# Mamba chunk step: moving the B evacuation and the inter-chunk scaling from the Vector engine to the Scalar engine, and masking C·B in place in PSUM

A Trainium2 kernel in raw Bass, reviewed for correctness before it was run.

## The reference

~~~python
import numpy as np
import jax
import jax.numpy as jnp
def _softmax(x, axis=-1):
    return jax.nn.softmax(x, axis=axis)
def _gelu(x):
    return jax.nn.gelu(x, approximate=True)
def _silu(x):
    return jax.nn.silu(x)
def _sigmoid(x):
    return jax.nn.sigmoid(x)
def _layernorm(x, axis=-1, eps=1e-05):
    m = jnp.mean(x, axis=axis, keepdims=True)
    v = jnp.var(x, axis=axis, keepdims=True)
    return (x - m) / jnp.sqrt(v + eps)
def _scatter_add(tgt, idx, src, axis=0):
    return tgt.at[idx].add(src)
def _segment_sum(src, seg, n):
    return jax.ops.segment_sum(src, seg, n)
kernel_name = 'mk_sandwich_d2_jaxref_r8_024935'
def setup_inputs(seed: int=0):
    np.random.seed(seed)
    _w = jnp.asarray
    def _L0_attn_setup():
        import jax, jax.numpy as jnp
        import numpy as np
        import math
        B, L, D, H = (32, 64, 512, 32)
        HD = D // H
        key = jax.random.key(seed)
        ks = jax.random.split(key, 9)
        s = 1.0 / math.sqrt(D)
        return {'x': jax.random.normal(ks[0], (B, L, D), jnp.float32), 'Wq': jax.random.normal(ks[1], (D, D), jnp.float32) * s, 'bq': jax.random.normal(ks[2], (D,), jnp.float32) * s, 'Wk': jax.random.normal(ks[3], (D, D), jnp.float32) * s, 'bk': jax.random.normal(ks[4], (D,), jnp.float32) * s, 'Wv': jax.random.normal(ks[5], (D, D), jnp.float32) * s, 'bv': jax.random.normal(ks[6], (D,), jnp.float32) * s, 'Wo': jax.random.normal(ks[7], (D, D), jnp.float32) * s, 'bo': jax.random.normal(ks[8], (D,), jnp.float32) * s}
    _L0_attn_in = _L0_attn_setup()
    def _L0_ffn_setup():
        import jax, jax.numpy as jnp
        import numpy as np
        B, S, H, I, R = (4, 32, 512, 1792, 4)
        def _anemll_linear(x, w, su, sv):
            w_eff = w * (su @ sv)
            return jnp.einsum('bsh,oh->bso', x, w_eff)
        key = jax.random.key(seed)
        ks = jax.random.split(key, 10)
        sd = 0.02
        return {'x': jax.random.normal(ks[0], (B, S, H), dtype=jnp.float32), 'gate_w': jax.random.normal(ks[1], (I, H), dtype=jnp.float32) * sd, 'gate_su': jax.random.normal(ks[2], (I, R), dtype=jnp.float32) * 0.5, 'gate_sv': jax.random.normal(ks[3], (R, H), dtype=jnp.float32) * 0.5, 'up_w': jax.random.normal(ks[4], (I, H), dtype=jnp.float32) * sd, 'up_su': jax.random.normal(ks[5], (I, R), dtype=jnp.float32) * 0.5, 'up_sv': jax.random.normal(ks[6], (R, H), dtype=jnp.float32) * 0.5, 'down_w': jax.random.normal(ks[7], (H, I), dtype=jnp.float32) * sd, 'down_su': jax.random.normal(ks[8], (H, R), dtype=jnp.float32) * 0.5, 'down_sv': jax.random.normal(ks[9], (R, I), dtype=jnp.float32) * 0.5}
    _L0_ffn_in = _L0_ffn_setup()
    def _L1_attn_setup():
        import jax, jax.numpy as jnp
        import numpy as np
        from jax import lax
        H = 64
        P = 64
        N = 128
        G = 8
        K = 4
        D_MODEL = 512
        I = H * P
        GN = G * N
        CONV_DIM = I + 2 * GN
        PROJ = I + CONV_DIM + H
        EPS = 1e-05
        GROUP_SIZE = I // G
        def _reference_tuple_inner(hidden_states, in_proj_w, conv_weight, conv_bias, dt_bias, A_log, D, norm_weight, out_proj_w):
            B, L, _ = hidden_states.shape
            proj = jnp.einsum('bld,pd->blp', hidden_states, in_proj_w)
            gate = proj[..., :I]
            hbc = proj[..., I:I + CONV_DIM]
            dt = proj[..., -H:]
            pad = jnp.pad(hbc, ((0, 0), (K - 1, 0), (0, 0)))
            conv = conv_bias
            for k in range(K):
                conv = conv + pad[:, k:k + L, :] * conv_weight[:, k]
            xBC = jax.nn.silu(conv)
            x = xBC[..., :I].reshape(B, L, H, P)
            Bm = xBC[..., I:I + GN].reshape(B, L, G, N)
            Cm = xBC[..., I + GN:].reshape(B, L, G, N)
            hpg = H // G
            B_h = jnp.repeat(Bm, hpg, axis=2)
            C_h = jnp.repeat(Cm, hpg, axis=2)
            dt_p = jax.nn.softplus(dt + dt_bias)
            A = -jnp.exp(A_log)
            dA = jnp.exp(dt_p * A)
            dtx = dt_p[..., None] * x
            def step(state, inp):
                dA_t, dtx_t, B_t, C_t = inp
                state = state * dA_t[..., None, None] + dtx_t[..., None] * B_t[:, :, None, :]
                y_t = jnp.einsum('bhpn,bhn->bhp', state, C_t)
                return (state, y_t)
            xs = (jnp.moveaxis(dA, 1, 0), jnp.moveaxis(dtx, 1, 0), jnp.moveaxis(B_h, 1, 0), jnp.moveaxis(C_h, 1, 0))
            state0 = jnp.zeros((B, H, P, N), jnp.float32)
            final_state, ys = lax.scan(step, state0, xs)
            y = jnp.moveaxis(ys, 0, 1) + x * D[None, None, :, None]
            y = y.reshape(B, L, I)
            yg = y.reshape(B, L, G, GROUP_SIZE)
            var = jnp.mean(yg * yg, axis=-1, keepdims=True)
            yn = (yg * lax.rsqrt(var + EPS)).reshape(B, L, I) * norm_weight
            yn = yn * jax.nn.silu(gate)
            out = jnp.einsum('bli,di->bld', yn, out_proj_w)
            conv_state_new = jnp.moveaxis(hbc[:, L - (K - 1):, :], 1, 2)
            return (out, conv_state_new, final_state)
        key = jax.random.key(seed)
        ks = jax.random.split(key, 6)
        B, L = (2, 256)
        s = 0.02
        return {'hidden_states': jax.random.normal(ks[0], (B, L, D_MODEL), jnp.float32), 'in_proj_w': jax.random.normal(ks[1], (PROJ, D_MODEL), jnp.float32) * s, 'conv_weight': jax.random.normal(ks[2], (CONV_DIM, K), jnp.float32) * s, 'conv_bias': jnp.zeros((CONV_DIM,), jnp.float32), 'dt_bias': jnp.ones((H,), jnp.float32), 'A_log': jnp.log(jnp.arange(1, H + 1, dtype=jnp.float32)), 'D': jnp.ones((H,), jnp.float32), 'norm_weight': jnp.ones((I,), jnp.float32), 'out_proj_w': jax.random.normal(ks[3], (D_MODEL, I), jnp.float32) * s}
    _L1_attn_in = _L1_attn_setup()
    def _L1_ffn_setup():
        import jax, jax.numpy as jnp
        import numpy as np
        H = 512
        I = 1376
        B, S = (2, 256)
        key = jax.random.key(seed)
        k1, k2, k3 = jax.random.split(key, 3)
        x = jax.random.normal(k1, (B, S, H), dtype=jnp.float32)
        w_gate_up = jax.random.normal(k2, (2 * I, H), dtype=jnp.float32) * 0.02
        w_down = jax.random.normal(k3, (H, I), dtype=jnp.float32) * 0.02
        return {'x': x, 'w_gate_up': w_gate_up, 'w_down': w_down}
    _L1_ffn_in = _L1_ffn_setup()
    _d = {'L0_attn_x': _L0_attn_in['x'], 'L0_attn_Wq': _L0_attn_in['Wq'], 'L0_attn_bq': _L0_attn_in['bq'], 'L0_attn_Wk': _L0_attn_in['Wk'], 'L0_attn_bk': _L0_attn_in['bk'], 'L0_attn_Wv': _L0_attn_in['Wv'], 'L0_attn_bv': _L0_attn_in['bv'], 'L0_attn_Wo': _L0_attn_in['Wo'], 'L0_attn_bo': _L0_attn_in['bo'], 'L0_ffn_gate_w': _L0_ffn_in['gate_w'], 'L0_ffn_gate_su': _L0_ffn_in['gate_su'], 'L0_ffn_gate_sv': _L0_ffn_in['gate_sv'], 'L0_ffn_up_w': _L0_ffn_in['up_w'], 'L0_ffn_up_su': _L0_ffn_in['up_su'], 'L0_ffn_up_sv': _L0_ffn_in['up_sv'], 'L0_ffn_down_w': _L0_ffn_in['down_w'], 'L0_ffn_down_su': _L0_ffn_in['down_su'], 'L0_ffn_down_sv': _L0_ffn_in['down_sv'], 'L1_attn_in_proj_w': _L1_attn_in['in_proj_w'], 'L1_attn_conv_weight': _L1_attn_in['conv_weight'], 'L1_attn_conv_bias': _L1_attn_in['conv_bias'], 'L1_attn_dt_bias': _L1_attn_in['dt_bias'], 'L1_attn_A_log': _L1_attn_in['A_log'], 'L1_attn_D': _L1_attn_in['D'], 'L1_attn_norm_weight': _L1_attn_in['norm_weight'], 'L1_attn_out_proj_w': _L1_attn_in['out_proj_w'], 'L1_ffn_w_gate_up': _L1_ffn_in['w_gate_up'], 'L1_ffn_w_down': _L1_ffn_in['w_down']}
    _x0 = _d['L0_attn_x']
    _d['L0_attn_x'] = jax.random.normal(jax.random.fold_in(jax.random.key(seed), 1), (2, 1024, 512), dtype=_x0.dtype)
    del _x0
    return _d
def reference(L0_attn_x, L0_attn_Wq, L0_attn_bq, L0_attn_Wk, L0_attn_bk, L0_attn_Wv, L0_attn_bv, L0_attn_Wo, L0_attn_bo, L0_ffn_gate_w, L0_ffn_gate_su, L0_ffn_gate_sv, L0_ffn_up_w, L0_ffn_up_su, L0_ffn_up_sv, L0_ffn_down_w, L0_ffn_down_su, L0_ffn_down_sv, L1_attn_in_proj_w, L1_attn_conv_weight, L1_attn_conv_bias, L1_attn_dt_bias, L1_attn_A_log, L1_attn_D, L1_attn_norm_weight, L1_attn_out_proj_w, L1_ffn_w_gate_up, L1_ffn_w_down):
    def _L0_attn_ref(x, Wq, bq, Wk, bk, Wv, bv, Wo, bo):
        import jax, jax.numpy as jnp
        import numpy as np
        import math
        B, L, D, H = (32, 64, 512, 32)
        HD = D // H
        b, l, d = x.shape
        h, hd = (H, HD)
        q = (x @ Wq.T + bq).reshape(b, l, h, hd).transpose(0, 2, 1, 3)
        k = (x @ Wk.T + bk).reshape(b, l, h, hd).transpose(0, 2, 1, 3)
        v = (x @ Wv.T + bv).reshape(b, l, h, hd).transpose(0, 2, 1, 3)
        scores = jnp.einsum('bhqd,bhkd->bhqk', q, k) / math.sqrt(hd)
        causal = jnp.tril(jnp.ones((l, l), bool))
        scores = jnp.where(causal, scores, -jnp.inf)
        att = jax.nn.softmax(scores, axis=-1)
        out = jnp.einsum('bhqk,bhkd->bhqd', att, v)
        out = out.transpose(0, 2, 1, 3).reshape(b, l, d)
        return out @ Wo.T + bo
    def _L0_ffn_ref(x, gate_w, gate_su, gate_sv, up_w, up_su, up_sv, down_w, down_su, down_sv):
        import jax, jax.numpy as jnp
        import numpy as np
        B, S, H, I, R = (4, 32, 512, 1792, 4)
        def _anemll_linear(x, w, su, sv):
            w_eff = w * (su @ sv)
            return jnp.einsum('bsh,oh->bso', x, w_eff)
        a = _anemll_linear(x, gate_w, gate_su, gate_sv)
        b = _anemll_linear(x, up_w, up_su, up_sv)
        d = jax.nn.silu(a) * b
        return _anemll_linear(d, down_w, down_su, down_sv)
    def _L1_attn_ref(hidden_states, in_proj_w, conv_weight, conv_bias, dt_bias, A_log, D, norm_weight, out_proj_w):
        import jax, jax.numpy as jnp
        import numpy as np
        from jax import lax
        H = 64
        P = 64
        N = 128
        G = 8
        K = 4
        D_MODEL = 512
        I = H * P
        GN = G * N
        CONV_DIM = I + 2 * GN
        PROJ = I + CONV_DIM + H
        EPS = 1e-05
        GROUP_SIZE = I // G
        def _reference_tuple_inner(hidden_states, in_proj_w, conv_weight, conv_bias, dt_bias, A_log, D, norm_weight, out_proj_w):
            B, L, _ = hidden_states.shape
            proj = jnp.einsum('bld,pd->blp', hidden_states, in_proj_w)
            gate = proj[..., :I]
            hbc = proj[..., I:I + CONV_DIM]
            dt = proj[..., -H:]
            pad = jnp.pad(hbc, ((0, 0), (K - 1, 0), (0, 0)))
            conv = conv_bias
            for k in range(K):
                conv = conv + pad[:, k:k + L, :] * conv_weight[:, k]
            xBC = jax.nn.silu(conv)
            x = xBC[..., :I].reshape(B, L, H, P)
            Bm = xBC[..., I:I + GN].reshape(B, L, G, N)
            Cm = xBC[..., I + GN:].reshape(B, L, G, N)
            hpg = H // G
            B_h = jnp.repeat(Bm, hpg, axis=2)
            C_h = jnp.repeat(Cm, hpg, axis=2)
            dt_p = jax.nn.softplus(dt + dt_bias)
            A = -jnp.exp(A_log)
            dA = jnp.exp(dt_p * A)
            dtx = dt_p[..., None] * x
            def step(state, inp):
                dA_t, dtx_t, B_t, C_t = inp
                state = state * dA_t[..., None, None] + dtx_t[..., None] * B_t[:, :, None, :]
                y_t = jnp.einsum('bhpn,bhn->bhp', state, C_t)
                return (state, y_t)
            xs = (jnp.moveaxis(dA, 1, 0), jnp.moveaxis(dtx, 1, 0), jnp.moveaxis(B_h, 1, 0), jnp.moveaxis(C_h, 1, 0))
            state0 = jnp.zeros((B, H, P, N), jnp.float32)
            final_state, ys = lax.scan(step, state0, xs)
            y = jnp.moveaxis(ys, 0, 1) + x * D[None, None, :, None]
            y = y.reshape(B, L, I)
            yg = y.reshape(B, L, G, GROUP_SIZE)
            var = jnp.mean(yg * yg, axis=-1, keepdims=True)
            yn = (yg * lax.rsqrt(var + EPS)).reshape(B, L, I) * norm_weight
            yn = yn * jax.nn.silu(gate)
            out = jnp.einsum('bli,di->bld', yn, out_proj_w)
            conv_state_new = jnp.moveaxis(hbc[:, L - (K - 1):, :], 1, 2)
            return (out, conv_state_new, final_state)
        return _reference_tuple_inner(hidden_states, in_proj_w, conv_weight, conv_bias, dt_bias, A_log, D, norm_weight, out_proj_w)[0]
    def _L1_ffn_ref(x, w_gate_up, w_down):
        import jax, jax.numpy as jnp
        import numpy as np
        H = 512
        I = 1376
        B, S = (2, 256)
        gate_up = jnp.einsum('bsh,oh->bso', x, w_gate_up)
        d = gate_up.shape[-1] // 2
        h = jax.nn.silu(gate_up[..., :d]) * gate_up[..., d:]
        return jnp.einsum('bsi,hi->bsh', h, w_down)
    x = L0_attn_x
    x = x + _layernorm(_L0_attn_ref(_layernorm(x, axis=-1), L0_attn_Wq, L0_attn_bq, L0_attn_Wk, L0_attn_bk, L0_attn_Wv, L0_attn_bv, L0_attn_Wo, L0_attn_bo), axis=-1)
    x = x + _layernorm(_L0_ffn_ref(_layernorm(x, axis=-1), L0_ffn_gate_w, L0_ffn_gate_su, L0_ffn_gate_sv, L0_ffn_up_w, L0_ffn_up_su, L0_ffn_up_sv, L0_ffn_down_w, L0_ffn_down_su, L0_ffn_down_sv), axis=-1)
    x = x + _layernorm(_L1_attn_ref(_layernorm(x, axis=-1), L1_attn_in_proj_w, L1_attn_conv_weight, L1_attn_conv_bias, L1_attn_dt_bias, L1_attn_A_log, L1_attn_D, L1_attn_norm_weight, L1_attn_out_proj_w), axis=-1)
    x = x + _layernorm(_L1_ffn_ref(_layernorm(x, axis=-1), L1_ffn_w_gate_up, L1_ffn_w_down), axis=-1)
    return x
_drawn_inputs = setup_inputs
def setup_inputs(seed=0):
    import zlib
    import numpy as np
    out = dict(_drawn_inputs(seed))
    spreads = {'L1_attn_conv_bias': (0.0, 0.1),
     'L1_attn_dt_bias': (1.0, 0.2),
     'L1_attn_D': (1.0, 0.2),
     'L1_attn_norm_weight': (1.0, 0.2)}
    factors = {}
    for name, (base, spread) in spreads.items():
        noise = np.random.default_rng([zlib.crc32(name.encode()), seed]).standard_normal(out[name].shape)
        drawn = base * np.exp(spread * noise) if base else spread * noise
        out[name] = jnp.asarray(drawn.astype(out[name].dtype))
    for name, factor in factors.items():
        out[name] = (out[name] * factor).astype(out[name].dtype)
    return out
~~~

## The kernel before

This version passed the check below.

Parts that the change does not touch are left out, as marked.

~~~python
from contextlib import ExitStack
import concourse.bass as bass
from concourse import mybir
ALU = mybir.AluOpType
ACT = mybir.ActivationFunctionType
AX = mybir.AxisListType
F32 = mybir.dt.float32
F32R = mybir.dt.float32r
BF16 = mybir.dt.bfloat16
B, L, D = 2, 1024, 512
P = 128
TT = L // P
KT = D // P
HALF = 512
EPS = 1e-5
NEG = -1e30
AH, HD = 32, 16
QUAD = 4
NQ = AH // QUAD
VW = HD + 1
ROWS = 3 * HD
NF0 = 1792 // P
NF1 = (1376 + P - 1) // P
RANK = 4
MH, MP, MN, MG, MK = 64, 64, 128, 8, 4
HPG = MH // MG
GI = HPG * MP
XT = GI // P
CT = XT + 2
UNITS = 2 * MG
CPH = HALF // P
PROJ_AT = [(0, 1), (2,), (3, 4), (5,)]
SPLIT_AT = {1: (0, 1), 2: (2,), 3: (3, 4), 4: (5,)}
W_PER_G = CT + KT + XT
PROJ_PER_B = 2 * CT * MG
START = 1
ATT, PROJ, FFN0, STEPS_DT, MAMBA, FFN1, PHASES = range(7)
POST, PRE = range(2)
def build(nc, x, w_attn, qk_bias, bv, bo, w_ffn0, lr0, lr0_const, w_ffn1,
          w_mamba, w_dt, conv_par, dt_bias, a_log, d_skip, out):
    ctx = ExitStack()
    with ctx:
        def sb(name, shape, dt=F32, stack=ctx):
            return stack.enter_context(nc.sbuf_tensor(name, shape, dt))
        def sem(name):
            return ctx.enter_context(nc.semaphore(name))
        banks = ctx.enter_context(nc.psum_tensor("banks", [P, 8, HALF], F32))
        bank = [banks[:, i, :] for i in range(8)]
        X = sb("X", [P, TT, D])
        Y = sb("Y", [P, TT, D])
# ... lines 51 to 67 left out
        with ExitStack() as s:
            V = sb("V", [P, TT, AH, VW], stack=s)
# ... lines 70 to 110 left out
        with ExitStack() as s:
            EC, WE, ED, DTH, AHI, ALO = range(6)
            tab = sb("tab", [P, 6, TT, MH], stack=s)
            d_half = sb("d_half", [P, MH], stack=s)
            with ExitStack() as s2:
# ... lines 116 to 122 left out
                cpar = sb("cpar", [P, CT * (MK + 1) + XT], stack=s2)
                gt = sb("gt", [P, 6, TT, HPG], stack=s2)
                gd = sb("gd", [P, 2, HPG], stack=s2)
                xbc = [sb(f"xbc{i}", [P, CT, HALF], stack=s2) for i in range(2)]
                carry = sb("carry", [P, CT, MK - 1], stack=s2)
                conv = [sb(f"conv{i}", [P, HALF], stack=s2) for i in range(2)]
                with ExitStack() as s3:
                    wdt_raw = sb("wdt_raw", [P, KT, MH], stack=s3)
                    wdt_hi = sb("wdt_hi", [P, KT, MH], F32R, stack=s3)
                    wdt_lo = sb("wdt_lo", [P, KT, MH], F32R, stack=s3)
                    dtb = sb("dtb", [P, MH], stack=s3)
                    alog = sb("alog", [P, MH], stack=s3)
                    neg_a = sb("neg_a", [P, MH], stack=s3)
                    dsk = sb("dsk", [P, MH], stack=s3)
                    dt_turned = sb("dt_turned", [MH, L], stack=s3)
                    dt_in = sb("dt_in", [P, TT, MH], stack=s3)
                    dt_abs = sb("dt_abs", [P, TT, MH], stack=s3)
                    dt_sp = sb("dt_sp", [P, TT, MH], stack=s3)
                    a_all = sb("a_all", [P, TT, MH], stack=s3)
                    a_r = sb("a_r", [P, TT, MH], F32R, stack=s3)
                x_tm = sb("x_tm", [P, GI], stack=s2)
                b_tm = sb("b_tm", [P, MN], stack=s2)
                cb = sb("cb", [P, P], stack=s2)
                au_hi = sb("au_hi", [P, HPG, P], F32R, stack=s2)
                au_lo = sb("au_lo", [P, HPG, P], F32R, stack=s2)
                decay = sb("decay", [P, HPG, P], stack=s2)
                xdt = sb("xdt", [P, GI], stack=s2)
                xw = sb("xw", [P, GI], stack=s2)
                xd = sb("xd", [P, GI], stack=s2)
                state = sb("state", [P, GI], stack=s2)
                g_th = sb("g_th", [P, GI], stack=s2)
                yv = sb("yv", [P, GI], stack=s2)
                ss = sb("ss", [P, 1], stack=s2)
                rg = sb("rg", [P, 1], stack=s2)
                yn = sb("yn", [P, GI], stack=s2)
                yt_hi = sb("yt_hi", [P, XT, P], F32R, stack=s2)
                yt_lo = sb("yt_lo", [P, XT, P], F32R, stack=s2)
        consts_ready = sem("consts_ready")
        phase_end = sem("phase_end")
        held_waits = sem("held_waits")
        x_in = [sem("x_in0"), sem("x_in1")]
        out_done = [sem("out_done0"), sem("out_done1")]
        var_ready, rstd_ready = [sem("post_var"), sem("pre_var")], [sem("post_rstd"), sem("pre_rstd")]
        y_normed, x_added = sem("y_normed"), sem("x_added")
# ... lines 167 to 178 left out
        exp_done = [sem("exp_done0"), sem("exp_done1")]
        masked = [sem("masked0"), sem("masked1")]
        pv_done, ot_ready, o_zero = sem("pv_done"), sem("ot_ready"), sem("o_zero")
        F = [{n: sem(f"{n}_{i}") for n in (
# ... lines 183 to 189 left out
        m_hi, m_split, cpar_in = sem("m_hi"), sem("m_split"), sem("cpar_in")
        gt_ready, m_zero = sem("gt_ready"), sem("m_zero")
        proj_done, gate_done = sem("proj_done"), sem("gate_done")
        pre_ready, conv_ready, cth_ready, xbc_ready = (
            sem(n) for n in ("pre_ready", "conv_ready", "cth_ready", "xbc_ready"))
        gate_th, gate_used = sem("gate_th"), sem("gate_used")
        xtr_done, x_tm_ready = sem("xtr_done"), sem("x_tm_ready")
        bc_done, bc_ready = sem("bc_done"), sem("bc_ready")
        au_ready, d_done, decay_ready, m_ready = (sem(n) for n in ("au_ready", "d_done", "decay_ready", "m_ready"))
        pool_x = sem("pool_x")
        inter_done, inter_used, intra_done, y_ready = (
            sem(n) for n in ("inter_done", "inter_used", "intra_done", "y_ready"))
        ss_ready, rg_ready, yn_ready = sem("ss_ready"), sem("rg_ready"), sem("yn_ready")
        yt_done, yt_hi_ready, yt_ready, mo_done, mo_used = (
            sem(n) for n in ("yt_done", "yt_hi_ready", "yt_ready", "mo_done", "mo_used"))
        st_mm, state_ready, state_dec = sem("st_mm"), sem("state_ready"), sem("state_dec")
        started = [*out_done, phase_end, *exp_done, ot_ready, mt_in, gate_used, gate_done, yn_ready, yt_ready, x_tm_ready,
                   bc_ready, d_done, decay_ready, pool_x, inter_done, inter_used, intra_done, y_ready, ss_ready,
                   mo_done, mo_used, st_mm]
        block = ctx.enter_context(nc.Block())
        def held(eng, semaphore, value):
# ... lines 211 to 216 left out
        STEPS = [(s, j) for s in range(2) for j in range(CPH * (s + 1))]
        PIECES = [(h, i, s, min((i + 1) * P - s * HALF, HALF), s == i // CPH)
                  for h in range(QUAD) for i in range(TT) for s in range(i // CPH + 1)]
        NS, NP = len(STEPS), len(PIECES)
        RING = 4 * (NQ // 2) + TT + NQ * (NP + 3)
        RING_BANKS = (4, 5, 7)
        STACKED = 16 * 6 * QUAD
        AHEAD = 6
# ... lines 225 to 259 left out
        ORDER = list(attention_order())
# ... lines 261 to 395 left out
        def _(pe):
# ... lines 397 to 487 left out
            with pe.Fori(0, B) as b:
# ... lines 489 to 492 left out
                for what, *arg in ORDER:
# ... lines 494 to 548 left out
                    elif what == "values":
# ... lines 550 to 555 left out
                        for p in range(2):
                            if j * P >= s * HALF:
                                pe.wait_ge(masked[p], b * (NQ * TT) + (t * TT + j + 1))
                            else:
                                pe.wait_ge(exp_done[p], START + it + 1)
# ... lines 561 to 648 left out
                def m_group(g, first, last):
                    uses = m_uses(last)
                    at = 0
                    for c in range(TT):
                        it = (b * MG + g) * TT + c
                        s, ck = c // CPH, slice(c % CPH * P, (c % CPH + 1) * P)
                        start = first and c == 0
                        if c % CPH == 0:
# ... lines 657 to 662 left out
                        pe.wait_ge(mo_used, START + (it if start else it - 1))
                        pe.wait_ge(bc_ready, START + it)
                        pe.transpose(bank[3][:, 0:P], xbc[s][:, XT, ck], ident[:])
                        pe.matmul(bank[3][:, P:2 * P], xbc[s][:, XT, ck], xbc[s][:, XT + 1, ck],
                                  start=True, stop=True, skip_group_check=True).then_inc(bc_done, 1)
                        if not start:
                            decays(it)
# ... lines 670 to 692 left out
                        tokens(bank[at % 2][:], c, wg_hi, wg_lo).then_inc(gate_done, 1)
                        at += 1
                        pe.wait_ge(state_ready, it + 1)
                        if c == 0:
                            pe.wait_ge(inter_used, START + it)
                        pe.matmul(bank[6][:], xbc[s][:, XT + 1, ck], state[:], start=True, stop=True
                                  ).then_inc(inter_done, 1)
                        pe.wait_ge(m_ready, it + 1)
                        pe.wait_ge(pool_x, START + it + 1)
                        pe.wait_ge(ss_ready, START + it)
                        for h in range(HPG):
                            r = pe.matmul(bank[7][:, h * MP:(h + 1) * MP], decay[:, h, :], xdt[:, h * MP:(h + 1) * MP],
                                          start=True, stop=True, skip_group_check=True)
                        r.then_inc(intra_done, 1)
                        if not start:
                            if c == 1:
                                pe.wait_ge(m_split, b * (MG * W_PER_G) + g * W_PER_G + W_PER_G)
                            pe.wait_ge(bc_ready, START + it + 1)
                            project_out(it - 1)
                        if c < TT - 1:
                            pe.wait_ge(inter_used, START + it + 1)
                            pe.matmul(bank[6][:], b_tm[:], xw[:], start=True, stop=True).then_inc(st_mm, 1)
                for ft in range(CT):
                    if ft >= 2:
                        pe.wait_ge(conv_ready, b * PROJ_PER_B + ft - 1)
                    project(0, 0, ft)
                    if ft == 1:
                        decay_sums()
                        leave(pe, b, STEPS_DT)
                pe.wait_ge(dt_exp, b * 3 + 3)
                enter(pe, b, MAMBA)
                m_group(0, True, False)
                with pe.Fori(1, MG - 1) as g:
                    m_group(g, False, False)
                m_group(MG - 1, False, True)
                turn_out((b + 1) * (MG * TT) - 1)
                project_out((b + 1) * (MG * TT) - 1)
                leave(pe, b, MAMBA)
                norm_turn(b * 4 + 3)
                enter(pe, b, FFN1)
                ffn(b, 1, NF1, False)
                leave(pe, b, FFN1)
        @block.scalar
        def _(act):
# ... lines 737 to 739 left out
            def normed_y(e):
                for i in range(TT):
                    if i % CPH == 0:
                        act.wait_ge(rstd_ready[POST], e * 2 + i // CPH + 1)
                    act.activation(Y[:, i, :], Y[:, i, :], ACT.Identity, scale=rstd[:, POST, i:i + 1],
                                   bias=shift[:, POST, i:i + 1]).then_inc(y_normed, 1)
            def normed_x(e):
                for i in range(TT + 1):
                    if i < TT:
                        if i % CPH == 0:
                            act.wait_ge(rstd_ready[PRE], e * 2 + i // CPH + 1)
                        if i >= 2:
                            act.wait_ge(xt_done, e * TT + i - 1)
                        act.activation(xn[:, i % 2, :], X[:, i, :], ACT.Identity, scale=rstd[:, PRE, i:i + 1],
                                       bias=shift[:, PRE, i:i + 1]).then_inc(xn_ready, 1)
                    if i > 0:
                        act.wait_ge(xt_done, e * TT + i)
                        act.copy(xhi[:, :, (i - 1) * P:i * P], turned(bank[(i - 1) % 2])).then_inc(xt_hi, 1)
            def ffn(b, i, n):
                f = F[i]
                def hidden(p, par, first=False):
                    for s in range(2):
# ... lines 762 to 765 left out
                        if not first:
                            act.wait_ge(f["dn_done"], (b * n + p * 2 + par) * TT - TT)
                        act.copy(h_hi[par][:, s * HALF:(s + 1) * HALF], hf[:, s, :]).then_inc(f["hi_done"], 1)
                hidden(0, 0, True)
                hidden(0, 1, True)
# ... lines 771 to 775 left out
            with act.Fori(0, B) as b:
# ... lines 777 to 779 left out
                for what, *arg in ORDER:
                    if what == "proj":
# ... lines 782 to 789 left out
                        act.activation(part_hi[:, which, s * HALF:(s + 1) * HALF], bank[RING_BANKS[ring % 3]],
                                       ACT.Identity, bias=qk_b[:, which:which + 1]).then_inc(part_hi_ready, 1)
                        ring += 1
                    elif what in ("piece", "values_in", "maxima", "turn"):
                        ring += 1
                    elif what == "score" and arg[2] % 2:
# ... lines 796 to 802 left out
                        act.activation(probs[n % 2][:, 2 * p:2 * p + 2, 0:w], banks[:, 2 * p:2 * p + 2, 0:w],
                                       ACT.Exp, scale=1.0 / HD ** 0.5).then_inc(exp_done[p], 1)
                leave(act, b, ATT)
                enter(act, b, PROJ)
                for i in range(TT):
                    act.wait_ge(at_done, b * TT + i + 1)
                    act.copy(xhi[:, :, i * P:(i + 1) * P], turned(bank[2 + i % 2])).then_inc(at_hi, 1)
                leave(act, b, PROJ)
                normed_y(b * 4 + 0)
# ... lines 812 to 818 left out
                def split_hi(dst, n, g):
                    act.wait_ge(m_raw_in[n % 2], (b * (MG * W_PER_G // 2) + g * (W_PER_G // 2) + n // 2) * 16 + 16)
                    raw = m_raw[:, n % 2, :]
                    if n >= CT + KT:
                        col = CT * (MK + 1) + (n - CT - KT)
                        act.activation(raw, raw, ACT.Copy, scale=cpar[:, col:col + 1])
                        act.drain()
                    act.copy(dst, raw).then_inc(m_hi, 1)
                held(act, cpar_in, (b * MG + 1) * 16)
                for n in range(2):
# ... lines 829 to 833 left out
                act.drain()
                act.activation(dt_abs[:], dt_abs[:], ACT.Exp, scale=-1.0)
                act.drain()
                act.activation(dt_sp[:], dt_abs[:], ACT.Ln, bias=ones[:, 0:1]).then_inc(dt_soft, 1)
                for n in range(2, CT):
                    split_hi(wx_hi[:, n, :], n, 0)
                for k in (EC, WE, ED):
                    act.wait_ge(dt_cs, b * 3 + k + 1)
                    act.activation(tab[:, k, :, :].rearrange("p c h -> p (c h)"), bank[5 + k], ACT.Exp
                                   ).then_inc(dt_exp, 1)
                leave(act, b, STEPS_DT)
                def before_conv(src, pi, n, s, first=False):
# ... lines 846 to 849 left out
                    if not s:
                        act.copy(carry[:, ft, :], src[:, HALF - MK + 1:HALF])
                    o = ft * (MK + 1)
                    act.activation(conv[par][:], src, ACT.Identity, scale=cpar[:, o + MK - 1:o + MK],
                                   bias=cpar[:, o + MK:o + MK + 1]).then_inc(pre_ready, 1)
                def conv_tanh(pi, n, s):
                    act.wait_ge(conv_ready, pi + 1)
                    act.activation(xbc[s][:, n % CT, :], conv[n % 2][:], ACT.Tanh, scale=0.5).then_inc(cth_ready, 1)
                def turned_hi(it):
                    act.wait_ge(yt_done, it + 1)
                    act.wait_ge(mo_done, START + it)
                    act.copy(yt_hi[:], turned(bank[2])).then_inc(yt_hi_ready, 1)
                def decay_exp(it):
                    act.wait_ge(d_done, START + it + 1)
                    act.wait_ge(intra_done, START + it)
                    act.activation(decay[:].rearrange("p (a h) l -> p a (h l)", a=2), banks[:, 4:6, :], ACT.Exp
                                   ).then_inc(decay_ready, 1)
                def m_group(g, first, last):
                    uses = m_uses(last)
                    at = 0
                    p0 = b * PROJ_PER_B + g * (2 * CT) + CT
                    def more_splits(c):
                        if c == 0:
                            for k in range(2, KT):
                                split_hi(wg_hi[:, k, :], CT + k, g)
                        if c == 1:
                            for k in range(2, XT):
                                split_hi(wy_hi[:, k, :], CT + KT + k, g)
                    for c in range(TT):
                        it = (b * MG + g) * TT + c
                        start = first and c == 0
                        act.wait_ge(xtr_done, it + 1)
                        act.wait_ge(pool_x, START + it)
                        act.copy(x_tm[:], bank[2]).then_inc(x_tm_ready, 1)
                        if not start:
                            decay_exp(it)
                        turned_yet = start
                        while uses[at][0] == "proj":
                            n = uses[at][1]
                            if n == CT:
                                held(act, cpar_in, (b * MG + g + 2) * 16)
                            s1 = 1 if n < CT else 0
                            before_conv(bank[at % 2], p0 + n, n, s1)
                            if not turned_yet:
                                turned_hi(it - 1)
                                turned_yet = True
                                more_splits(c)
                            if n % CT:
                                conv_tanh(p0 + (n - 1), n - 1, s1)
                            if n % CT == CT - 1:
                                conv_tanh(p0 + n, n, s1)
                            at += 1
                        if start:
                            decay_exp(it)
                        if not turned_yet:
                            turned_hi(it - 1)
                            more_splits(c)
                        act.wait_ge(gate_done, START + it + 1)
                        act.wait_ge(yn_ready, START + it)
                        act.activation(g_th[:], bank[at % 2], ACT.Tanh, scale=0.5).then_inc(gate_th, 1)
                        at += 1
                        act.wait_ge(y_ready, START + it + 1)
                        act.activation(bank[7], yv[:], ACT.Square, accum_out=ss[:]).then_inc(ss_ready, 1)
                        if c == 0:
                            act.wait_ge(mo_done, START + it)
                            for k in range(2):
                                split_hi(wy_hi[:, k, :], CT + KT + k, g)
                        if not last:
                            if c == TT - 1:
                                for k in range(2):
                                    split_hi(wg_hi[:, k, :], CT + k, g + 1)
                            for ft in SPLIT_AT.get(c, ()):
                                act.wait_ge(proj_done, b * PROJ_PER_B + g * (2 * CT) + (CT + ft + 1))
                                split_hi(wx_hi[:, ft, :], ft, g + 1)
                for n in range(CT):
                    pi = b * PROJ_PER_B + n
                    before_conv(bank[n % 2], pi, n, 0, n < 2)
                    if n:
                        conv_tanh(pi - 1, n - 1, 0)
                conv_tanh(b * PROJ_PER_B + (CT - 1), CT - 1, 0)
                for k in range(KT):
                    split_hi(wg_hi[:, k, :], CT + k, 0)
                enter(act, b, MAMBA)
# ... lines 933 to 945 left out
        def _(dve):
            dve.wait_ge(consts_ready, 1)
            def moments(kind, src, e, b=None):
                dve.drain()
                for h in range(2):
                    tiles = range(h * CPH, (h + 1) * CPH)
                    own = slice(h * CPH, (h + 1) * CPH)
                    for i in tiles:
                        if kind == PRE and e is not None:
# ... lines 955 to 961 left out
                    dve.drain()
                    dve.tensor_scalar(neg_mean[:, kind, own], mv[:, kind, own, 0], -1.0, None, ALU.mult)
                    dve.tensor_scalar(var_eps[:, kind, own], mv[:, kind, own, 1], EPS, None, ALU.add)
                    dve.drain().then_inc(var_ready[kind], 1)
            def norm_lo(e):
# ... lines 967 to 970 left out
            def ffn(b, i, n, lowrank):
                f = F[i]
                def scale(p, par, m):
                    it = (b * n + p * 2 + par) * 3 + m
                    dve.wait_ge(f["lr_done"], it + 1)
                    dve.tensor_tensor(f_raw[par][:, m, :], f_raw[par][:, m, :], bank[4 + (3 * par + m) % 2],
                                      ALU.mult).then_inc(f["weff"], 1)
                def hidden(t, par, s):
                    it = (b * n + t) * 2 + s
                    dve.drain()
                    dve.wait_ge(f["sg_done"], it + 1)
                    dve.wait_ge(f["u_done"], it + 1)
                    dve.tensor_tensor(hf[:, s, :], sg[:, s, :], bank[2 * s + 1], ALU.mult).then_inc(f["hf_done"], 1)
                def hidden_lo(t, par, s):
                    dve.wait_ge(f["hi_done"], (b * n + t) * 2 + s + 1)
# ... lines 986 to 1016 left out
            with dve.Fori(0, B) as b:
# ... lines 1018 to 1095 left out
                for i in range(TT + 1):
                    if i < TT:
                        dve.wait_ge(at_hi, b * TT + i + 1)
                        tok = slice(i * P, (i + 1) * P)
                        dve.tensor_tensor(xlo[:, :, tok], bank[2 + i % 2].rearrange("p (k t) -> p k t", t=P),
                                          xhi[:, :, tok].bitcast(F32), ALU.subtract).then_inc(at_free, 1)
# ... lines 1102 to 1115 left out
                def by_token(par_tile):
                    return par_tile[:].unsqueeze(1).broadcast_to([P, TT, MH])
                dve.wait_ge(dt_w_in, (b + 1) * 64)
                dve.tensor_scalar(d_half[:], dsk[:], 0.5, None, ALU.mult)
                for s in range(2):
                    dve.wait_ge(dt_turned_mm, b * 2 + s + 1)
# ... lines 1122 to 1127 left out
                dve.scalar_tensor_tensor(out=dt_sp[:], in0=dt_in[:], scalar=0.0, in1=dt_sp[:],
                                         op0=ALU.max, op1=ALU.add)
                dve.tensor_scalar(neg_a[:], neg_a[:], -1.0, None, ALU.mult)
                dve.drain()
                dve.tensor_tensor(a_all[:], dt_sp[:], by_token(neg_a), ALU.mult).then_inc(dt_a, 1)
                dve.tensor_scalar(tab[:, DTH, :, :], dt_sp[:], 0.5, None, ALU.mult)
                dve.drain()
                dve.tensor_copy(a_r[:], a_all[:])
# ... lines 1136 to 1138 left out
                dve.wait_ge(dt_exp, b * 3 + 3)
                dve.tensor_scalar(tab[:, EC, :, :], tab[:, EC, :, :], 0.5, None, ALU.mult)
                dve.scalar_tensor_tensor(out=tab[:, WE, :, :], in0=tab[:, WE, :, :], scalar=0.25, in1=dt_sp[:],
                                         op0=ALU.mult, op1=ALU.mult)
                leave(dve, b, STEPS_DT)
                def convolve(src, pi, n, s):
                    ft, par = n % CT, n % 2
                    dve.wait_ge(pre_ready, pi + 1)
                    for k in range(MK - 1):
                        lag, o = MK - 1 - k, ft * (MK + 1) + k
                        if s:
                            head = conv[par][:, 0:lag]
                            dve.scalar_tensor_tensor(out=head, in0=carry[:, ft, k:MK - 1], scalar=cpar[:, o:o + 1],
                                                     in1=head, op0=ALU.mult, op1=ALU.add)
                        rest = conv[par][:, lag:HALF]
                        r = dve.scalar_tensor_tensor(out=rest, in0=src[:, 0:HALF - lag], scalar=cpar[:, o:o + 1],
                                                     in1=rest, op0=ALU.mult, op1=ALU.add)
                        if k < MK - 2:
                            dve.drain()
                    r.then_inc(conv_ready, 1)
                def twice_silu(pi, n, s):
                    dve.wait_ge(cth_ready, pi + 1)
                    dve.scalar_tensor_tensor(out=xbc[s][:, n % CT, :], in0=xbc[s][:, n % CT, :], scalar=1.0,
                                             in1=conv[n % 2][:], op0=ALU.add, op1=ALU.mult).then_inc(xbc_ready, 1)
                def masked(it, sm):
                    dve.wait_ge(bc_done, it + 1)
                    dve.wait_ge(st_mm, START + sm)
                    dve.tensor_copy(b_tm[:], bank[3][:, 0:P])
                    dve.tensor_tensor(cb[:], bank[3][:, P:2 * P], quarter[:], ALU.mult).then_inc(bc_ready, 1)
                    dve.drain()
                    dve.wait_ge(decay_ready, START + it + 1)
                    dve.tensor_tensor(decay[:], decay[:], cb[:].unsqueeze(1).broadcast_to([P, HPG, P]), ALU.mult
                                      ).then_inc(m_ready, 1)
                def turned_lo(it):
                    dve.wait_ge(yt_hi_ready, it + 1)
                    dve.tensor_tensor(yt_lo[:], bank[2].rearrange("p (k t) -> p k t", t=P), yt_hi[:].bitcast(F32),
                                      ALU.subtract).then_inc(yt_ready, 1)
                def gather(it, c):
                    dve.wait_ge(mo_done, START + it + 1)
                    dve.tensor_tensor(Y[:, c, :], bank[3], Y[:, c, :], ALU.add).then_inc(mo_used, 1)
                def by_head(t):
                    return t.rearrange("p (h d) -> p h d", d=MP)
                def tables(g, s):
                    heads = bass.ds(g * HPG, HPG)
                    for kind in range(6):
                        dve.tensor_copy(gt[:, kind, s * CPH:(s + 1) * CPH, :],
                                        tab[:, kind, s * CPH:(s + 1) * CPH, heads])
                    dve.tensor_copy(gd[:, s, :], d_half[:, heads]).then_inc(gt_ready, 1)
                def m_group(g, first, last):
                    uses = m_uses(last)
                    at = 0
                    p0 = b * PROJ_PER_B + g * (2 * CT) + CT
                    sm = (b * MG + g) * (TT - 1)
                    held(dve, inter_done, START + (b * MG + g) * TT)
                    dve.memset(state[:], 0.0).then_inc(state_ready, 1)
                    for c in range(TT):
                        it = (b * MG + g) * TT + c
                        start = first and c == 0
                        if not start:
                            masked(it, sm + c)
                        turned = start
                        while uses[at][0] == "proj":
                            n = uses[at][1]
                            s1 = 1 if n < CT else 0
                            convolve(bank[at % 2], p0 + n, n, s1)
                            if not turned:
                                turned_lo(it - 1)
                                turned = True
                            if n % CT:
                                twice_silu(p0 + (n - 1), n - 1, s1)
                            if n % CT == CT - 1:
                                twice_silu(p0 + n, n, s1)
                            at += 1
                        if start:
                            masked(it, sm)
                        if not turned:
                            turned_lo(it - 1)
                        dve.wait_ge(gate_th, it + 1)
                        dve.scalar_tensor_tensor(out=g_th[:], in0=g_th[:], scalar=1.0, in1=bank[at % 2],
                                                 op0=ALU.add, op1=ALU.mult).then_inc(gate_used, 1)
                        at += 1
                        dve.wait_ge(inter_done, START + it + 1)
                        dve.tensor_tensor(by_head(yv[:]), by_head(bank[6]),
                                          gt[:, EC, c, :].unsqueeze(2).broadcast_to([P, HPG, MP]), ALU.mult
                                          ).then_inc(inter_used, 1)
                        dve.drain()
                        dve.wait_ge(intra_done, START + it + 1)
                        dve.tensor_tensor(yv[:], yv[:], bank[7], ALU.add)
                        dve.drain()
                        dve.wait_ge(pool_x, START + it + 1)
                        dve.tensor_tensor(yv[:], yv[:], xd[:], ALU.add).then_inc(y_ready, 1)
                        if c == 1:
                            tables(g, 1)
                        if c == TT - 2 and not last:
                            tables(g + 1, 0)
                        if not start:
                            gather(it - 1, (c - 1) % TT)
                        if c < TT - 1:
                            dve.wait_ge(st_mm, START + sm + (c + 1))
                            dve.wait_ge(state_dec, sm + (c + 1))
                            dve.tensor_tensor(state[:], state[:], bank[6], ALU.add).then_inc(state_ready, 1)
                        dve.wait_ge(rg_ready, it + 1)
                        dve.scalar_tensor_tensor(out=yn[:], in0=yv[:], scalar=rg[:], in1=g_th[:],
                                                 op0=ALU.mult, op1=ALU.mult).then_inc(yn_ready, 1)
                tables(0, 0)
                for n in range(CT):
                    pi = b * PROJ_PER_B + n
# ... lines 1246 to 1266 left out
        def _(pool):
            pool.memset(ones[:], 1.0)
            pool.memset(half_neg[:], -0.5)
            for m, v in ((ident, 0.0), (quarter, 0.25)):
                pool.memset(m[:], v)
            pool.drain()
# ... lines 1273 to 1275 left out
            select(ident, ident, ALU.not_equal, 1, -1, 1.0)
            select(quarter, quarter, ALU.is_ge, -1, 1, 0.0)
            select(upto, ones, ALU.is_ge, -1, 1, 0.0)
            select(after, ones, ALU.is_gt, 1, -1, 0.0)
# ... lines 1280 to 1284 left out
            def split(hi, lo, raw):
                pool.tensor_scalar(hi, raw, 1.0, 1.0, ALU.mult, ALU.mult)
                pool.drain()
                return pool.tensor_tensor(lo, raw, hi.bitcast(F32), ALU.subtract)
            def root(kind, e, h):
                own = slice(h * CPH, (h + 1) * CPH)
                pool.wait_ge(var_ready[kind], e * 2 + h + 1)
                pool.tensor_tensor(rstd[:, kind, own], var_eps[:, kind, own], half_neg[:, 0:CPH], ALU.pow)
# ... lines 1293 to 1329 left out
            with pool.Fori(0, B) as b:
# ... lines 1331 to 1339 left out
                for what, *arg in ORDER:
# ... lines 1341 to 1359 left out
                    elif what == "score" and arg[2] % 2:
                        t, n, p = arg[0], arg[1], arg[2] // 2
                        s, j = STEPS[n]
                        if j * P >= s * HALF:
                            held(pool, exp_done[p], START + b * (NQ * NS) + (t * NS + n) + 1)
                            own = probs[n % 2][:, 2 * p:2 * p + 2, 0:P]
                            pool.affine_select(out=own, in_=own, compare_op=ALU.is_ge, fill=0.0, base=0,
                                               pattern=[[0, 2], [1, P]], channel_multiplier=-1
                                               ).then_inc(masked[p], 1)
                        if (t, n, p) == (NQ - 1, NS // 2, 0):
                            held(pool, wo_in, b * 32 + 32)
# ... lines 1371 to 1387 left out
                def decay_terms(c, it):
# ... lines 1389 to 1393 left out
                    r.then_inc(au_ready, 1)
                def by_head(t):
                    return t.rearrange("p (h d) -> p h d", d=MP)
                def per_head(t):
                    return t.unsqueeze(2).broadcast_to([P, HPG, MP])
                def m_group(g, first, last):
                    sm = (b * MG + g) * (TT - 1)
                    for c in range(TT):
# ... lines 1402 to 1405 left out
                        if c < TT - 1:
                            pool.wait_ge(st_mm, START + sm + c)
                            pool.tensor_tensor(by_head(xw[:]), by_head(x_tm[:]), per_head(gt[:, WE, c, :]), ALU.mult)
                        pool.wait_ge(y_ready, START + it)
# ... lines 1410 to 1417 left out
                        if c < TT - 1:
                            pool.wait_ge(state_ready, it + 1)
                            pool.wait_ge(inter_done, START + it + 1)
                            pool.tensor_tensor(by_head(state[:]), by_head(state[:]), per_head(gt[:, ED, c, :]),
                                               ALU.mult).then_inc(state_dec, 1)
                            if c == CPH - 1:
                                held(pool, gt_ready, (b * MG + g) * 2 + 2)
# ... lines 1425 to 1458 left out
def kernel(**inputs):
# ... lines 1460 to 1510 left out
    for name, v in arrays.items():
        v = np.ascontiguousarray(v)
        feed[f"in_{name}"] = v
        args[name] = nc.dram_tensor(f"in_{name}", v.shape, mybir.dt.from_np(v.dtype), kind="ExternalInput").ap()
    args["out"] = nc.dram_tensor("out_y", (B, L, D), F32, kind="ExternalOutput").ap()
# ... lines 1516 to 1519 left out
~~~

## The change

The change takes work off the Vector engine in the per-chunk Mamba loop. ScalarE now copies the transposed B tile into `b_tm` and scales the inter-chunk product from bank 6 into `yv`, head by head, with `gt[:, EC, c, h:h+1]` as its scale. The causal mask is applied to the C·B scores in place in bank 3, so the SBUF tile `cb` and its copy disappear. `bc_ready` and `inter_used` move to ScalarE with unchanged counts, and the first chunk gets an explicit wait before the state matmul.

~~~diff
--- before.py
+++ after.py
@@ -141,9 +141,8 @@
                     a_all = sb("a_all", [P, TT, MH], stack=s3)
                     a_r = sb("a_r", [P, TT, MH], F32R, stack=s3)
                 x_tm = sb("x_tm", [P, GI], stack=s2)
                 b_tm = sb("b_tm", [P, MN], stack=s2)
-                cb = sb("cb", [P, P], stack=s2)
                 au_hi = sb("au_hi", [P, HPG, P], F32R, stack=s2)
                 au_lo = sb("au_lo", [P, HPG, P], F32R, stack=s2)
                 decay = sb("decay", [P, HPG, P], stack=s2)
                 xdt = sb("xdt", [P, GI], stack=s2)
@@ -710,8 +709,10 @@
                             pe.wait_ge(bc_ready, START + it + 1)
                             project_out(it - 1)
                         if c < TT - 1:
                             pe.wait_ge(inter_used, START + it + 1)
+                            if start:
+                                pe.wait_ge(bc_ready, START + it + 1)
                             pe.matmul(bank[6][:], b_tm[:], xw[:], start=True, stop=True).then_inc(st_mm, 1)
                 for ft in range(CT):
                     if ft >= 2:
                         pe.wait_ge(conv_ready, b * PROJ_PER_B + ft - 1)
@@ -880,8 +881,11 @@
                         start = first and c == 0
                         act.wait_ge(xtr_done, it + 1)
                         act.wait_ge(pool_x, START + it)
                         act.copy(x_tm[:], bank[2]).then_inc(x_tm_ready, 1)
+                        act.wait_ge(bc_done, it + 1)
+                        act.wait_ge(st_mm, START + (b * MG + g) * (TT - 1) + c)
+                        act.copy(b_tm[:], bank[3][:, 0:P]).then_inc(bc_ready, 1)
                         if not start:
                             decay_exp(it)
                         turned_yet = start
                         while uses[at][0] == "proj":
@@ -907,8 +911,14 @@
                         act.wait_ge(gate_done, START + it + 1)
                         act.wait_ge(yn_ready, START + it)
                         act.activation(g_th[:], bank[at % 2], ACT.Tanh, scale=0.5).then_inc(gate_th, 1)
                         at += 1
+                        act.wait_ge(inter_done, START + it + 1)
+                        act.wait_ge(gt_ready, (b * MG + g) * 2 + c // CPH + 1)
+                        for h in range(HPG):
+                            own = slice(h * MP, (h + 1) * MP)
+                            r = act.activation(yv[:, own], bank[6][:, own], ACT.Identity, scale=gt[:, EC, c, h:h + 1])
+                        r.then_inc(inter_used, 1)
                         act.wait_ge(y_ready, START + it + 1)
                         act.activation(bank[7], yv[:], ACT.Square, accum_out=ss[:]).then_inc(ss_ready, 1)
                         if c == 0:
                             act.wait_ge(mo_done, START + it)
@@ -1159,16 +1169,15 @@
                 def twice_silu(pi, n, s):
                     dve.wait_ge(cth_ready, pi + 1)
                     dve.scalar_tensor_tensor(out=xbc[s][:, n % CT, :], in0=xbc[s][:, n % CT, :], scalar=1.0,
                                              in1=conv[n % 2][:], op0=ALU.add, op1=ALU.mult).then_inc(xbc_ready, 1)
-                def masked(it, sm):
+                def masked(it):
+                    cb = bank[3][:, P:2 * P]
                     dve.wait_ge(bc_done, it + 1)
-                    dve.wait_ge(st_mm, START + sm)
-                    dve.tensor_copy(b_tm[:], bank[3][:, 0:P])
-                    dve.tensor_tensor(cb[:], bank[3][:, P:2 * P], quarter[:], ALU.mult).then_inc(bc_ready, 1)
+                    dve.tensor_tensor(cb, cb, quarter[:], ALU.mult)
                     dve.drain()
                     dve.wait_ge(decay_ready, START + it + 1)
-                    dve.tensor_tensor(decay[:], decay[:], cb[:].unsqueeze(1).broadcast_to([P, HPG, P]), ALU.mult
+                    dve.tensor_tensor(decay[:], decay[:], cb.unsqueeze(1).broadcast_to([P, HPG, P]), ALU.mult
                                       ).then_inc(m_ready, 1)
                 def turned_lo(it):
                     dve.wait_ge(yt_hi_ready, it + 1)
                     dve.tensor_tensor(yt_lo[:], bank[2].rearrange("p (k t) -> p k t", t=P), yt_hi[:].bitcast(F32),
@@ -1194,9 +1203,9 @@
                     for c in range(TT):
                         it = (b * MG + g) * TT + c
                         start = first and c == 0
                         if not start:
-                            masked(it, sm + c)
+                            masked(it)
                         turned = start
                         while uses[at][0] == "proj":
                             n = uses[at][1]
                             s1 = 1 if n < CT else 0
@@ -1209,20 +1218,16 @@
                             if n % CT == CT - 1:
                                 twice_silu(p0 + n, n, s1)
                             at += 1
                         if start:
-                            masked(it, sm)
+                            masked(it)
                         if not turned:
                             turned_lo(it - 1)
                         dve.wait_ge(gate_th, it + 1)
                         dve.scalar_tensor_tensor(out=g_th[:], in0=g_th[:], scalar=1.0, in1=bank[at % 2],
                                                  op0=ALU.add, op1=ALU.mult).then_inc(gate_used, 1)
                         at += 1
-                        dve.wait_ge(inter_done, START + it + 1)
-                        dve.tensor_tensor(by_head(yv[:]), by_head(bank[6]),
-                                          gt[:, EC, c, :].unsqueeze(2).broadcast_to([P, HPG, MP]), ALU.mult
-                                          ).then_inc(inter_used, 1)
-                        dve.drain()
+                        dve.wait_ge(inter_used, START + it + 1)
                         dve.wait_ge(intra_done, START + it + 1)
                         dve.tensor_tensor(yv[:], yv[:], bank[7], ALU.add)
                         dve.drain()
                         dve.wait_ge(pool_x, START + it + 1)
~~~

## The check

The check is the build for the chip, then a run in the instruction-level simulator with its race detector on. The run must end, and the outputs must be finite and agree with the reference within bounds. The ways it can end:

A. it passes
B. a data race: two accesses to the same memory (SBUF, PSUM or DRAM) that nothing orders, a PSUM bank conflict among them
C. a semaphore race: a wait that different increments can meet, or an increment or clear that is not ordered with a wait and can change what the wait sees
D. deadlock or hang: instructions wait on each other for ever, whether the build finds the cycle, the simulator stops, or the run times out
E. NaN or inf turns up in an output or on the way
F. wrong values: finite, but they differ from the reference by more than the check allows
G. a read of memory that was never written or still holds another tile's data, or an access out of bounds
H. the build refuses the kernel: no space, an operand or instruction that the hardware rules do not allow, or a check of the builder such as low-precision accumulation
I. the chip stops the program with an error

## The review, before the run

**Bank 3, the riskiest area.** PE writes the B transpose to columns 0:P and C·B to P:2P, then raises `bc_done`. Before the change only VectorE read the bank at this point. Now two engines do:
- ScalarE runs `act.wait_ge(bc_done, it + 1)`, waits on `st_mm`, then does `act.copy(b_tm[:], bank[3][:, 0:P])`.
- VectorE runs `dve.wait_ge(bc_done, it + 1)`, then `dve.tensor_tensor(cb, cb, quarter[:], ALU.mult)`, which reads and writes `bank[3][:, P:2 * P]`.

Both start from the same `bc_done` value and neither waits for the other. For non-start chunks VectorE enters `masked(it)` first in the trip. Its latest news from ScalarE is from trip it-1. Its wait on `decay_ready`, which ScalarE raises after the copy, comes only after the in-place multiply. In the other direction, ScalarE's `st_mm` wait concerns the previous chunk's PE matmul, so it does not put the copy behind this trip's multiply.

The columns are disjoint, but bank and partitions are the same. The Trainium skill's page "PSUM — Partial Sum Buffer" says any two engines in one bank and quadrant at once collide, at disjoint columns too, and reads count.

Trip it=1 (b=0, g=0, c=1) is the first exposed case. At it=0 `masked` runs after the convolutions, whose `pre_ready` waits put it behind the copy. Simulated timing may separate the two in many trips. ScalarE's weight splits (`SPLIT_AT`, `more_splits`) shift its position over the c values, so an overlap is plausible even for a detector that looks at time. For one that looks at ordering, the pair is plainly unordered.

Other visible ScalarE/VectorE pairs on a shared bank are chained, among them: `pre_ready` before `convolve`, `yt_hi_ready` before `turned_lo`, `gate_th` before the gate product, `y_ready` before the Square into bank 7.

**Bank 3 against PE: safe.** VectorE now holds the bank until `m_ready`. PE passes `pe.wait_ge(m_ready, it + 1)` before `project_out(it - 1)` and before the next transposes, and it also waits on `bc_ready`.

**`b_tm`: safe.** ScalarE's wait `START + (b * MG + g) * (TT - 1) + c` is the old `sm + c`, so the previous state matmul has read the tile. PE sees `bc_ready` at START+it+1 before reading, through `project_out` or the new `if start` wait.

**`yv`: safe.** ScalarE has waited for `yn_ready` at START+it, so VectorE's last read is done. The eight writes retire in order and the last raises `inter_used`. VectorE waits for that before adding bank 7.

**Bank 6: safe.** PE's state matmul waits for `inter_used` at START+it+1. The c=0 inter matmul waits at START+it. Later ones wait for `state_ready`.

**`gt`: counts agree.** Each batch raises `gt_ready` 1+8+7=16 times, which is MG*2. ScalarE waits for (b*8+g)*2 + c//4 + 1. `tables(g, 1)` at c=1 and `tables(g + 1, 0)` at c=6 overwrite halves that ScalarE finished with, by VectorE's own `inter_used` waits.

**Deadlock: none found.** ScalarE's new early waits need PE to reach trip it. PE needs `bc_ready` and `mo_used` from earlier trips, which do not depend on ScalarE's trip it. `inter_done` needs the gate product, the earlier `state_ready` and, at c=0, the previous trip's `inter_used`. `m_split` at c=1 needs ScalarE's c=1 splits, which stand behind only two of that trip's new waits, `bc_done` and the c=0 `st_mm`.

**Semaphores.** After the initial START, `bc_ready` and `inter_used` each have one incrementing engine, ScalarE, once per trip.

**Legality and numerics.** Each VectorE instruction has one PSUM input, and the PSUM write is fp32. Identity with a [P,1] scale is the same multiply as before. Dropping `cb` moves later tiles by 512 bytes. The Mamba tiles over the dt tiles remain used only after the phase change.

Least trusted place: the ScalarE copy beside the VectorE in-place multiply, both on bank 3.

A 0.20, B 0.70, C 0.02, D 0.03, E 0.01, F 0.01, G 0.01, H 0.01, I 0.01

Forecast: B

## The result

The version failed with a data race.

~~~text
PsumBankConflict: PSUM bank conflict (core 0): Activation READ(banks) and the earlier DVE WRITE(banks) both use PSUM bank 3, partitions 0-31, and nothing orders them: the earlier instruction is DVE instruction #1154 and engine Activation is only synchronized with DVE instructions through #1151. Two engines may not access one 2048-byte PSUM bank within the same 32-partition quadrant at the same time, reads included and whether or not their bytes overlap (here partitions 0-127 on DVE and 0-127 on Activation): the bank is one single-ported RAM per partition and the hardware does not arbitrate. On trn2 the NEFF runs to completion and NRT reports TRAINIUM_NC_ERROR_TYPE_PSUM_COLLISION (NRT_EXEC_COMPLETED_WITH_ERR, code 1004), a colliding read can return corrupted data and a colliding Activation or DVE write is mostly dropped; measured for every pairing of a PE write, an Activation read or write and a DVE read or write in one block, clean across quadrants and across banks. Order the two with a semaphore wait, or put them on different banks. (neuron-cc's scheduler fences such pairs, in a pass concourse does not run; Tile serializes the accesses to each PSUM bank.)
Prior Instruction I-14598 : DVE TensorTensor wait:S[bc_done]>=R[DVE_tmp_14574] out=[dt.float32@banks_set+1664:[[4096, 128], [1, 128]]] in=[dt.float32@banks_set+1664:[[4096, 128], [1, 128]], dt.float32@quarter_set:[[128, 128], [1, 128]]] op=AluOpType.mult 
Current Instruction I-10271 : ACT TensorCopy wait:S[st_mm]>=R[Activation_tmp_10268] out=[dt.float32@b_tm_set:[[128, 128], [1, 128]]] in=[dt.float32@banks_set+1536:[[4096, 128], [1, 128]]]  update:S[bc_ready]++1
  F
~~~

## The repair

A later version passed the same check. Against the failing version:

~~~diff
--- before.py
+++ after.py
@@ -1166,19 +1166,19 @@
                         if k < MK - 2:
                             dve.drain()
                     r.then_inc(conv_ready, 1)
                 def twice_silu(pi, n, s):
                     dve.wait_ge(cth_ready, pi + 1)
                     dve.scalar_tensor_tensor(out=xbc[s][:, n % CT, :], in0=xbc[s][:, n % CT, :], scalar=1.0,
                                              in1=conv[n % 2][:], op0=ALU.add, op1=ALU.mult).then_inc(xbc_ready, 1)
                 def masked(it):
                     cb = bank[3][:, P:2 * P]
-                    dve.wait_ge(bc_done, it + 1)
+                    dve.wait_ge(bc_ready, START + it + 1)
                     dve.tensor_tensor(cb, cb, quarter[:], ALU.mult)
                     dve.drain()
                     dve.wait_ge(decay_ready, START + it + 1)
                     dve.tensor_tensor(decay[:], decay[:], cb.unsqueeze(1).broadcast_to([P, HPG, P]), ALU.mult
                                       ).then_inc(m_ready, 1)
                 def turned_lo(it):
                     dve.wait_ge(yt_hi_ready, it + 1)
                     dve.tensor_tensor(yt_lo[:], bank[2].rearrange("p (k t) -> p k t", t=P), yt_hi[:].bitcast(F32),
                                       ALU.subtract).then_inc(yt_ready, 1)
~~~

## Why

The fault is that the change gives bank 3 a second reader without ordering it against the first. In trip `it`, PE fills the bank and raises `bc_done`. ScalarE then executes, with its `st_mm` wait between the two lines,

`act.wait_ge(bc_done, it + 1)`
`act.copy(b_tm[:], bank[3][:, 0:P]).then_inc(bc_ready, 1)`

and VectorE, in `masked(it)`, executes

`dve.wait_ge(bc_done, it + 1)`
`dve.tensor_tensor(cb, cb, quarter[:], ALU.mult)`

where `cb` is `bank[3][:, P:2 * P]`. Both are released by the same PE event, and neither waits for the other.

The addresses in the message confirm the pair. Offset 1664 is 3*512+128, the C·B half that VectorE reads and writes. Offset 1536 is 3*512, the transposed B half that ScalarE reads. The columns are disjoint, but bank 3 and the partitions are shared.

ScalarE's other waits in this trip do not help. `xtr_done`, `pool_x` and `st_mm` concern PE and GpSimd work that does not wait for this multiply. Its newest knowledge of VectorE comes from the previous trip, by `y_ready` directly or by `mo_used` through PE. ScalarE also copies `x_tm` before it turns to bank 3, so VectorE can get there first, which is the order the message reports.

The message says ScalarE is synchronized through VectorE instruction #1151, while the multiply is #1154. A gap of three fits the code if separate waits are not counted. After the `y_ready` add (no gather in trip 0), or after the gather, come the state add, the `yn` product and then the masking multiply. The message does not say what it counts, and a group's first trip gives the same gap: `yn` product, state memset, multiply. So it does not identify the trip.

Before the change, VectorE did both the B copy and the mask, and the bank rule in the message concerns two engines. Moving the B copy to ScalarE created the race. The in-place mask makes VectorE's access a write, but it is not the root: by the message's rule, "reads included", the old `cb` multiply into SBUF would still have clashed with the copy (not run).

The repair is one line:

`dve.wait_ge(bc_ready, START + it + 1)`

`bc_ready` starts at START and rises once per trip, on the ScalarE copy itself. The value START+it+1 therefore means that trip `it`'s copy is complete. It also covers `bc_done`, because the copy waited for `bc_done` at it+1. VectorE's multiply now starts only after ScalarE's copy of that trip is complete.

The opposite direction was already closed. VectorE's last use of `cb` raises `m_ready`, PE waits for that before its next writes to the bank, and ScalarE's next copy waits for the following `bc_done`. This is a real ordering and not a silenced check, and the later version passed.

No cycle arises. In the printed lines, ScalarE's route to the copy needs nothing that VectorE does from this trip's multiply on, and the repaired version ran to its end. The old `masked` already waited for the same `st_mm` value. The price is that masking starts after ScalarE's copies; no timing is shown.

The remaining changed lines stay as they were in the version that passed: the per-head scaling into `yv`, the move of `inter_used`, the removal of the SBUF tile `cb`, and PE's extra `if start` wait.

## On a chip

It can, when the two accesses overlap in time. The Trainium skill's page "PSUM — Partial Sum Buffer" reports ScalarE and VectorE accesses to one bank and quadrant as colliding even at disjoint columns: the run ends with status 1004 and colliding reads mostly return wrong data, while a write that collides only with a read was measured to land intact. Both instructions read bank 3, so `b_tm` or the masked scores could be wrong. How often they would overlap in this kernel on a chip is not shown.

## The review in hindsight

The review was right. The deciding step was to list the engines released by `bc_done`: "Both start from the same `bc_done` value and neither waits for the other." It then checked each direction separately and found that ScalarE's `st_mm` wait and VectorE's `decay_ready` wait do not order the pair. It also applied the bank rule in spite of the disjoint columns.

One hedge was wider than the wording of the check warranted, which calls a data race two accesses "that nothing orders". "Simulated timing may separate the two in many trips" stood beside 0.20 on a pass. The message argues from ordering ("nothing orders them", synchronized "through #1151"), so an unordered pair was enough. The claim that trip it=1 is "the first exposed case" is plausible, but the message names no trip and does not confirm it.

## What to carry to other kernels

When work on a PSUM bank moves from one engine to another, list again every engine that the producer's semaphore releases. Two consumers that used to run on one engine and now run on two need a semaphore order between them, or different banks or quadrants. Check by bank and 32-partition quadrant, not by column, and count reads. Chaining the second consumer on the increment attached to the first consumer's instruction puts it after the first, provided no other increment can meet that wait, and it covers the producer too when the first consumer waited for it. Check as well that the producer's next write to the bank waits for both consumers.
